# A change to a kernel

A Trainium2 kernel in raw Bass. Each change is traced through the code before it is run; then its result is given, and at the end why.

## The inputs

From the reference program:

~~~python
kernel_name = 'mk_adj_resnorm_d4_adj_r2_6dda3e'
~~~

The reference program's inputs, by name, type and shape:

~~~text
x: float32 [8, 1024, 128]
adj: int32 [8, 1024, 1024]
L0_gnn_W_a: float32 [128, 128]
L0_gnn_bias: float32 [1, 128]
L1_gnn_W: float32 [128, 128]
L1_gnn_b: float32 [128]
L1_gnn_a: float32 [64, 1]
L2_gnn_W: float32 [128, 128]
L2_gnn_a: float32 [256, 1]
L3_gnn_W: float32 [128, 128]
L3_gnn_a: float32 [256, 1]
~~~

## The kernel

This version passes the check below. Parts that the changes do not touch are left out, as marked.

~~~python
import concourse.bass as bass
from concourse import mybir
from concourse.alu_op_type import AluOpType as ALU
from contextlib import ExitStack
F32 = mybir.dt.float32
BF16 = mybir.dt.bfloat16
I32 = mybir.dt.int32
ACT = mybir.ActivationFunctionType
AX = mybir.AxisListType
MAXIMUM = bass.bass_isa.ReduceOp.max
class Signal:
    def __init__(self, semaphore, per_round):
        self.sem, self.per_round = semaphore, per_round
    def at(self, rnd, k):
        return self.sem, rnd * self.per_round + k + 1
def graph_attention_stack(nc, x_in, adj_in, w0_in, bias0_in, w1_in, b1_in, a1_in, w2_in, a2_in, w3_in, a3_in, out):
    B, N, F = x_in.shape
    P = 128
    NT = N // P
    HALF = 512
    SLOTS = 2
    ROUNDS = B // SLOTS
# ... lines 23 to 25 left out
    MASKED = -float(2 ** 53)
    HEADS = {1: 4, 2: 1, 3: 1}
    DH = {l: F // HEADS[l] for l in HEADS}
    W = {0: w0_in, 1: w1_in, 2: w2_in, 3: w3_in}
    UNITS = [(1, s, h) for s in range(SLOTS) for h in range(HEADS[1])] + [(l, s, 0) for l in (2, 3) for s in range(SLOTS)]
    NU = len(UNITS)
    PREPS = [(l, s) for l in (1, 2, 3) for s in range(SLOTS)]
    NU1 = SLOTS * HEADS[1]
# ... lines 34 to 38 left out
    C1 = DH[1] + 1
    PARTS = 3
    BLOCKS_PER_BANK = 3
    x_v = x_in.rearrange("b (t p) f -> b p t f", p=P)
    out_v = out.rearrange("b (t p) f -> b p t f", p=P)
    adj_v = adj_in.rearrange("b (t p) m -> b t p m", p=P)
    ctx = ExitStack()
    with ctx:
        def sb(name, shape, dt=F32):
            return ctx.enter_context(nc.sbuf_tensor(name, shape, dt))
# ... lines 49 to 61 left out
        minus_half = sb("minus_half", [P, NT])
# ... lines 63 to 68 left out
        v1 = [sb(f"v1_{s}", [P, NT, PARTS, HEADS[1], 2 * C1], BF16) for s in range(SLOTS)]
        v = [v1[s][:, :, :, :, :].rearrange("p t a k c -> p (t a k c)")[:, 0:NT * 2 * (F + 1)].bitcast(F32).rearrange("p (t c) -> p t c", t=NT)
             for s in range(SLOTS)]
        v_rest = [sb(f"v_rest{i}", [P, NT, HEADS[1], C1]) for i in range(2)]
# ... lines 73 to 78 left out
        tmp = [sb(f"tmp{s}", [P, NT, F]) for s in range(SLOTS)]
# ... lines 80 to 87 left out
        top = sb("top", [P, NL0])
# ... lines 89 to 94 left out
        h_mean = [sb(f"h_mean{s}", [P, F]) for s in range(SLOTS)]
# ... lines 96 to 101 left out
        e_w = [sb(f"e_w{s}", [P, NT, 4]) for s in range(SLOTS)]
        d_w = [sb(f"d_w{s}", [P, NT, 4]) for s in range(SLOTS)]
        den = [sb(f"den{i}", [P, NT]) for i in range(2)]
# ... lines 105 to 110 stand in the diff
        scores_ps = [banks(0, 2), banks(2, 2)]
        probT_ps = banks(4, 2)
        av_ps = ps[:, 6, 0:F]
        maskT_ps = ps[:, 7, :].bitcast(BF16)
        prep_ps = {p: banks(0, 2) if p == (1, 0) else banks(6, 2) for p in PREPS}
        PREP_BANKS = {(1, 0): (2, 3, 7), (1, 1): (6, 7, 4), (2, 0): (6, 7, 4), (2, 1): (2, 3, 5), (3, 0): (0, 1, 4), (3, 1): (2, 3, 5)}
        UNIT_BANKS = {u: (0, 1) if u % 2 == 0 else (2, 3) for u in range(NU1)}
        UNIT_BANKS |= {u: (0, 1, 4) if u % 2 == 0 else (2, 3, 5) for u in range(NU1, NU)}
        PER_BANK = {1: 4, 2: 3, 3: 3}
        COLS = {1: 2 * C1, 2: F + 1, 3: F + 1}
        LINK_BANKS = (4, 5)
        LINK_GROUPS = [(0, 3, 4), (3, 3, 5), (6, 2, 4)]
        def unit_block(u, it):
            l = UNITS[u][0]
            b, i = divmod(it, PER_BANK[l])
            return ps[:, UNIT_BANKS[u][b], i * COLS[l]:(i + 1) * COLS[l]]
# ... lines 127 to 134 left out
        def bank_groups(u):
            l = UNITS[u][0]
            for b, first in enumerate(range(0, NT, PER_BANK[l])):
                n = min(PER_BANK[l], NT - first)
                yield first, n, ps[:, UNIT_BANKS[u][b], 0:n * COLS[l]].rearrange("p (t c) -> p t c", c=COLS[l])
# ... lines 140 to 142 left out
        def signal(name, per_round):
            primed.append(Signal(sem(name), per_round))
            return primed[-1]
        weights_in, zeroed, iota_done = sem("weights_in"), sem("zeroed"), sem("iota_done")
# ... lines 147 to 153 stand in the diff
        xT_done = signal("xT_done", SLOTS + len(PREPS))
        xT_made = signal("xT_made", SLOTS + len(PREPS))
        xw_done = signal("xw_done", SLOTS)
# ... lines 157 to 165 left out
        h_done = signal("h_done", len(PREPS))
        h_made = signal("h_made", 2 * SLOTS)
        mean_made = signal("mean_made", len(PREPS))
# ... lines 169 to 174 left out
        rows_done = signal("rows_done", len(PREPS))
        rows_read = signal("rows_read", len(PREPS))
        g_wide_made = signal("g_wide_made", NU1)
        g_spread = signal("g_spread", len(PREPS) - SLOTS)
        signs_made = signal("signs_made", NU1 * NT)
        compared_made = signal("compared_made", NU1 * NT)
        compared_used = signal("compared_used", NU1 * NT)
        links_done = signal("links_done", 2 * SLOTS)
        links_made = signal("links_made", 2 * SLOTS)
        product_made = signal("product_made", 2 * SLOTS)
        high_made = signal("high_made", 2 * SLOTS)
        rest_made = signal("rest_made", 2 * SLOTS)
        middle_made = signal("middle_made", 2 * SLOTS)
        v1_made = signal("v1_made", 2 * SLOTS)
# ... lines 189 to 194 stand in the diff
        x_raised = signal("x_raised", 3 * SLOTS)
        z_exp = signal("z_exp", 3 * SLOTS)
# ... lines 197 to 224 stand in the diff
                  + prepare(2, 1)[:3] + tiles("weights", 8, 3, 6) + tiles("weigh", 8, 3, 6) + prepare(2, 1)[3:]
                  + tiles("weights", 8, 6, 8) + tiles("weigh", 8, 6, 8)
                  + tiles("weights", 9, 0, 8) + tiles("weigh", 9, 0, 8)
                  + [("read", 8), ("exp_z", 2, 0), ("residual", 2, 0), ("norm", 2, 0)] + prepare(3, 0)
                  + [("read", 9), ("exp_z", 2, 1), ("residual", 2, 1)] + tiles("weights", 10, 0, 2) + tiles("weigh", 10, 0, 2)
                  + [("norm", 2, 1)] + prepare(3, 1)[:3] + tiles("weights", 10, 2, 5) + tiles("weigh", 10, 2, 5) + prepare(3, 1)[3:]
                  + tiles("weights", 10, 5, 8) + tiles("weigh", 10, 5, 8)
# ... lines 232 to 238 stand in the diff
                sp.sem_inc(s.sem, 1)
            for l in W:
                sp.dma_start(w[l][:, 0:F], W[l]).then_inc(weights_in, 16)
            sp.dma_start(bias0[:, :], bias0_in.broadcast_to([P, F])).then_inc(weights_in, 16)
            sp.dma_start(b1[:, :], b1_in.rearrange("(a f) -> a f", a=1).broadcast_to([P, F])).then_inc(weights_in, 16)
            sp.dma_start(b1_col[:, :], b1_in.rearrange("(f a) -> f a", a=1)).then_inc(weights_in, 16)
            sp.wait_ge(zeroed, 1)
            D1 = DH[1]
            for k in range(HEADS[1]):
                rows = slice(k * D1, (k + 1) * D1)
                sp.dma_start(a_row[1][rows, k * D1:k * D1 + 1], a1_in[0:D1, :]).then_inc(weights_in, 16)
                sp.dma_start(a_col[1][rows, k:k + 1], a1_in[D1:2 * D1, :]).then_inc(weights_in, 16)
            sp.dma_start(a_col[2][:, :], a2_in[0:F, :]).then_inc(weights_in, 16)
            sp.dma_start(a_row[2][:, :], a2_in[F:2 * F, :]).then_inc(weights_in, 16)
# ... lines 253 to 268 stand in the diff
            T = nc.tensor
            pe.wait_ge(weights_in, 16 * WEIGHT_DMAS)
            pe.wait_ge(iota_done, 3)
# ... lines 272 to 287 left out
            with pe.Fori(0, ROUNDS) as rnd:
                def scores(n):
                    s, it = divmod(n, NT)
# ... lines 291 to 325 left out
                def prep_transpose(l, s):
                    i = PREPS.index((l, s))
                    pe.wait_ge(*x_made.at(rnd, 2 * (l - 1) + s + 1))
# ... lines 329 to 338 left out
                def prep_features(l, s):
# ... lines 340 to 346 left out
                    else:
                        pe.wait_ge(*unit_read.at(rnd, (None, None, None, NU1, NU1 + 1, NU1 + 2)[i]))
                    for first, n, dst in prep_groups(l, s):
                        for k in range(n):
                            last = T.matmul(dst[:, k, :], xT[s][:, (first + k) * P:(first + k + 1) * P], w[l][:, :], start=True, stop=True)
                    pe.wait_ge(*x_sum_made.at(rnd, i + 1))
                    T.matmul(mean_block(l, s), x_sum_wide[s][:, :], w[l][:, 0:F], start=True, stop=True).then_inc(h_done.sem, 1)
                def prep_rows(l, s):
                    i = PREPS.index((l, s))
# ... lines 356 to 358 left out
                        pe.wait_ge(*(h_made if l == 1 else v_made).at(rnd, 2 if l == 1 else 1))
                        if l == 2:
                            pe.wait_ge(*h_made.at(rnd, 3))
# ... lines 362 to 374 stand in the diff
                                for part in range(PARTS):
# ... lines 376 to 383 stand in the diff
                        pe.wait_ge(*unit_read.at(rnd, u - 1))
                    elif u == 1:
                        pe.wait_ge(*top_made.at(rnd, NL0))
                    for jt in range(NT):
                        q = u * NT + jt
                        pe.wait_ge(*compared_made.at(rnd, q + 1))
                        for it in range(NT):
                            for part in range(PARTS):
                                first = jt == 0 and part == 0 and it % PER_BANK[1] == 0
                                last = T.matmul(unit_block(u, it), compared[:, q % CRING, it * P:(it + 1) * P], v1[s][:, jt, part, k, :],
                                                start=first, stop=(jt == NT - 1 and part == PARTS - 1), skip_group_check=True)
                        last.then_inc(compared_used.sem, 1)
                        for f, a in after.get(jt, []):
                            f(*a)
                def weigh(u, jt):
                    l, s, k = UNITS[u]
                    if jt == 0:
                        pe.wait_ge(*v_made.at(rnd, u - NU1 + 1))
                        if l == 2:
                            pe.wait_ge(*h_made.at(rnd, SLOTS + s + 1))
                        pe.wait_ge(*mean_made.at(rnd, PREPS.index((l, s)) + 1))
                        if u == NU1:
                            pe.wait_ge(*unit_read.at(rnd, NU1 - 1))
# ... lines 407 to 409 left out
                    for it in range(NT):
                        first = jt == 0 and it % PER_BANK[l] == 0
# ... lines 412 to 414 left out
                for s in range(SLOTS):
                    pe.wait_ge(*x_in_done[s].at(rnd, 16))
                    if s == 0:
                        pe.wait_ge(*unit_read.at(rnd, 0))
# ... lines 419 to 424 left out
                for n in range(NL0 + 3):
# ... lines 426 to 428 left out
                    if 2 <= n < NL0 + 2:
                        transpose_probs(n - 2)
                    if n >= 3:
# ... lines 432 to 447 stand in the diff
                        steps[name](*args)
        @block.vector
        def _(dve):
            V = nc.vector
# ... lines 452 to 455 left out
            V.memset(minus_half[:, :], -0.5).then_inc(zeroed, 1)
            dve.wait_ge(weights_in, 16 * WEIGHT_DMAS)
            dve.wait_ge(zeroed, 1)
            V.tensor_scalar(b1_wide, ones[:, :], b1_col[:, 0:1], None, ALU.mult).then_inc(setup_dve, 1)
# ... lines 460 to 469 left out
            with dve.Fori(0, ROUNDS) as rnd:
                steps = [0]
                def chained(instruction):
                    steps[0] += 1
                    instruction.then_inc(dve_step.sem, 1)
                    dve.wait_ge(*dve_step.at(rnd, steps[0]))
                def make_mask(n):
# ... lines 477 to 480 left out
                    V.tensor_scalar(mask[:, n % MRING, :], raw[:, n % 2, :], 0.0, MASKED, ALU.is_le, ALU.mult).then_inc(mask_made.sem, 1)
                def row_top(n):
# ... lines 483 to 487 left out
                    V.tensor_scalar(neg_top[:, n:n + 1], top[:, n:n + 1], -1.0, None, ALU.mult).then_inc(top_made.sem, 1)
                def normalise0(n):
# ... lines 490 to 492 left out
                    V.scalar_tensor_tensor(out=z[n // NT][:, n % NT, :], in0=av_ps, scalar=inv_total[:, n:n + 1], in1=bias0[:, :],
                                           op0=ALU.mult, op1=ALU.add).then_inc(z0_made.sem, 1)
                def residual(l, s):
# ... lines 496 to 498 left out
                    else:
                        dve.wait_ge(*x_raised.at(rnd, SLOTS * (l - 1) + s + 1))
                    if l > 1:
                        dve.wait_ge(*unit_read.at(rnd, UNITS.index((l, s, 0)) + 1))
# ... lines 503 to 505 left out
                    else:
                        chained(V.scalar_tensor_tensor(out=x[s][:, :, :], in0=z[s][:, :, :], scalar=0.0, in1=x[s][:, :, :], op0=ALU.max, op1=ALU.add))
                        dve.wait_ge(*z_exp.at(rnd, EXP_INDEX[l, s] + 1))
                        if l == 0:
                            chained(V.tensor_scalar(tmp[s][:, :, :], tmp[s][:, :, :], 1.0, -1.0, ALU.min, ALU.add))
                            chained(V.tensor_tensor(x[s][:, :, :], tmp[s][:, :, :], x[s][:, :, :], ALU.add))
                        else:
                            chained(V.scalar_tensor_tensor(out=x[s][:, :, :], in0=tmp[s][:, :, :], scalar=1.0, in1=x[s][:, :, :], op0=ALU.min, op1=ALU.add))
                    for it in range(NT):
                        last = V.bn_stats(stats[s][:, it, :], x[s][:, it, :])
                    chained(last)
                    dve.sem_inc(dve_passed, 1)
                    for it in range(NT):
# ... lines 519 to 524 stand in the diff
                    last.then_inc(x_made.sem, 1)
                def terms(l, s):
                    i, H = PREPS.index((l, s)), HEADS[l]
                    dve.wait_ge(*h_done.at(rnd, i + 1))
                    for first, n, src in prep_groups(l, s):
                        if l == 1:
                            last = V.tensor_tensor(t[s][:, first:first + n, :], src[:, :, F:F + 2 * H], b1_t[:, :].rearrange("p (a h) -> p a h", a=1).broadcast_to([P, n, 2 * H]), ALU.add)
                        else:
                            last = V.tensor_copy(t[s][:, first:first + n, 0:1], src[:, :, F:F + 1])
                    chained(last)
                    V.tensor_reduce(t_top[s][:, 0:H], t[s][:, :, 0:H].rearrange("p t h -> p h t"), AX.X, ALU.max).then_inc(t_made.sem, 1)
                    if l == 1:
                        for first, n, src in prep_groups(l, s):
                            last = V.tensor_tensor(h[s][:, first:first + n, :], src[:, :, 0:F], b1[:, :].rearrange("p (a f) -> p a f", a=1).broadcast_to([P, n, F]), ALU.add)
                        last.then_inc(h_made.sem, 1)
                        dve.wait_ge(*h_made.at(rnd, s + 1))
                def mean(l, s):
                    i = PREPS.index((l, s))
                    dve.wait_ge(*h_done.at(rnd, i + 1))
                    if l == 1:
                        made = V.scalar_tensor_tensor(out=h_mean[s][:, :], in0=mean_block(l, s), scalar=1.0 / N, in1=b1[:, :], op0=ALU.mult, op1=ALU.add)
# ... lines 546 to 551 stand in the diff
                    wide_max = t_max[s][:, 0:H].rearrange("p (a h) -> p a h", a=1).broadcast_to([P, NT, H])
                    if l == 1:
                        chained(V.tensor_tensor(t_off[s][:, :, H:2 * H], t[s][:, :, H:2 * H], wide_max, ALU.add))
                        V.tensor_scalar(t_off[s][:, :, H:2 * H], t_off[s][:, :, H:2 * H], 0.0, None, ALU.max)
                    V.tensor_tensor(t_off[s][:, :, 0:H], t[s][:, :, 0:H], wide_max, ALU.subtract).then_inc(t_off_made.sem, 1)
                def values(l, s):
                    i = PREPS.index((l, s))
                    dve.wait_ge(*ed_made.at(rnd, i + 1))
                    if l == 1:
                        h4 = h[s][:, :, :].rearrange("p t (k d) -> p t k d", k=HEADS[1])
                        for i, weight in enumerate((ed_w[s], d_w[s])):
                            if s == 1:
                                dve.wait_ge(*v1_made.at(rnd, i + 1))
                            V.tensor_copy(v_rest[i][:, :, :, DH[1]:C1], weight[:, :, :].rearrange("p t (k a) -> p t k a", a=1))
                            V.tensor_tensor(v_rest[i][:, :, :, 0:DH[1]], h4,
                                            weight[:, :, :].rearrange("p t (k a) -> p t k a", a=1).broadcast_to([P, NT, HEADS[1], DH[1]]),
                                            ALU.mult).then_inc(product_made.sem, 1)
                        return
                    for first, n, src in prep_groups(l, s):
                        V.tensor_tensor(v[s][:, first:first + n, 0:F], src[:, :, 0:F], d_w[s][:, first:first + n, 0:1].broadcast_to([P, n, F]), ALU.mult)
                    V.tensor_copy(v[s][:, :, F:F + 1], d_w[s][:, :, 0:1]).then_inc(v_made.sem, 1)
                def read1(u):
# ... lines 574 to 583 left out
                    last.then_inc(unit_read.sem, 1)
                    dve.wait_ge(*unit_read.at(rnd, u + 1))
                    chained(V.scalar_tensor_tensor(out=den[0][:, :], in0=empty[s][:, :], scalar=float(N), in1=merged[:, :, DH[1]], op0=ALU.mult, op1=ALU.add))
                    chained(V.reciprocal(den[0][:, :], den[0][:, :]))
                    z_part = V.tensor_tensor(z[s][:, :, k * DH[1]:(k + 1) * DH[1]], merged[:, :, 0:DH[1]],
                                             den[0][:, :].rearrange("p (t a) -> p t a", a=1).broadcast_to([P, NT, DH[1]]), ALU.mult)
                    if k == HEADS[1] - 1:
                        z_part.then_inc(z1_made.sem, 1)
                def read(u):
                    l, s, k = UNITS[u]
                    if l == 1:
                        return read1(u)
                    dve.wait_ge(*weights_used.at(rnd, (u - NU1 + 1) * NT))
                    sums = den[u % 2]
                    for first, n, src in bank_groups(u):
# ... lines 599 to 610 stand in the diff
                        dve.wait_ge(*g_spread.at(rnd, u - NU1 + 1))
                        dve.wait_ge(*ed_made.at(rnd, PREPS.index((l, s)) + 1))
                    q = (u - NU1) * NT + jt
                    if q >= RING:
                        dve.wait_ge(*weights_used.at(rnd, q - RING + 1))
                    elif q >= RING - CRING // 2:
                        dve.wait_ge(*compared_used.at(rnd, NU1 * NT))
                    elif q < SRING // 2:
# ... lines 619 to 625 stand in the diff
                    if n + 1 < NL0:
                        make_mask(n + 1)
                    if n < NL0:
# ... lines 629 to 631 left out
                    for name, *args in L0_TAIL.get(n, []):
                        if name in TAIL_STEPS:
                            TAIL_STEPS[name](*args)
                for u in range(NU1):
                    l, s, k = UNITS[u]
# ... lines 637 to 656 left out
        def _(act):
            S = nc.scalar
            with act.Fori(0, ROUNDS) as rnd:
                def copy_xT(i, s, src):
                    act.wait_ge(*xT_done.at(rnd, i + 1))
                    if i < SLOTS:
                        act.wait_ge(*weights_used.at(rnd, 0))
                        S.activation(xT[s][:, :], src, ACT.Copy).then_inc(xT_made.sem, 1)
                    else:
                        S.activation(xT[s][:, :], src, ACT.Copy, accum_out=x_sum[s][:, 0:1]).then_inc(xT_made.sem, 1)
                        act.wait_ge(*xT_made.at(rnd, i + 1))
                        S.activation(x_sum_wide[s][:, :], ones[:, :], ACT.Copy, scale=x_sum[s][:, 0:1]).then_inc(x_sum_made.sem, 1)
                def copy_adjT(n):
                    act.wait_ge(*maskT_done.at(rnd, n + 1))
                    s, it = divmod(n, NT)
                    S.activation(adjT[s][:, :, it * P:(it + 1) * P], maskT_ps.rearrange("p (t i) -> p t i", t=NT), ACT.Copy,
                                 bias=1.0, scale=-1.0 / MASKED).then_inc(adjT_made.sem, 1)
                def positive(n):
# ... lines 675 to 677 left out
                    S.activation(pos[n % 2], scores_ps[n % 2], ACT.Relu, scale=1.0 / SLOPE0 - 1.0).then_inc(pos_made.sem, 1)
                def exponential(n):
# ... lines 680 to 682 left out
                    S.activation(prob[n % 2], pos[n % 2], ACT.Exp, bias=neg_top[:, n:n + 1], accum_out=total[:, n:n + 1]).then_inc(prob_made.sem, 1)
                def copy_probT(n):
                    act.wait_ge(*probT_done.at(rnd, n + 1))
# ... lines 686 to 696 stand in the diff
                def offsets(l, s):
                    act.wait_ge(*t_off_made.at(rnd, PREPS.index((l, s)) + 1))
                    H = HEADS[l]
                    if l == 1:
                        S.activation(ed_w[s][:, :, 0:H], t_off[s][:, :, 0:H], ACT.Exp)
                    else:
                        S.activation(e_w[s][:, :, 0:H], t_off[s][:, :, 0:H], ACT.Exp, scale=1.0 - SLOPE)
# ... lines 704 to 715 stand in the diff
                        for first, n, src in prep_groups(l, s):
                            last = S.activation(h[s][:, first:first + n, :], src[:, :, 0:F], ACT.Copy, bias=-1.0)
                        last.then_inc(h_made.sem, 1)
                def spread(l, s):
                    i = PREPS.index((l, s))
                    act.wait_ge(*rows_done.at(rnd, i + 1))
                    if l == 1:
                        act.wait_ge(*g_wide_made.at(rnd, HEADS[1] * s))
                        S.activation(g_rows[:, :], prep_ps[l, s], ACT.Identity, bias=b1_s[:, 0:1]).then_inc(rows_read.sem, 1)
                    else:
                        u = UNITS.index((l, s, 0))
                        act.wait_ge(*t_max_made.at(rnd, i + 1))
                        if u - GRING < NU1:
                            act.wait_ge(*signs_made.at(rnd, (u - GRING + 1) * NT))
                        else:
                            act.wait_ge(*weights_made.at(rnd, (u - GRING - NU1 + 1) * NT))
                        S.activation(g_wide[:, u % GRING, :], prep_ps[l, s], ACT.Relu, bias=t_max[s][:, 0:1]).then_inc(rows_read.sem, 1)
                        act.wait_ge(*rows_read.at(rnd, i + 1))
                        S.activation(g_wide[:, u % GRING, :], g_wide[:, u % GRING, :], ACT.Exp, scale=-(1.0 - SLOPE)).then_inc(g_spread.sem, 1)
                def sign(u, jt):
# ... lines 736 to 744 left out
                    S.activation(signs[:, q % SRING, :], g_wide[:, u % GRING, :], ACT.Sign, bias=t[s][:, jt, k:k + 1]).then_inc(signs_made.sem, 1)
                def copy_links(s, half):
                    act.wait_ge(*links_done.at(rnd, 2 * s + half + 1))
                    if s == 1 and half == 0:
                        act.wait_ge(*unit_read.at(rnd, HEADS[1]))
# ... lines 750 to 756 stand in the diff
                    act.wait_ge(*xw_done.at(rnd, s + 1))
                    S.activation(h[s][:, :, :], banks(4 + 2 * s, 2).rearrange("p (t f) -> p t f", f=F), ACT.Copy, scale=SLOPE0).then_inc(xw_made.sem, 1)
                for n in range(NL0 + 3):
# ... lines 760 to 767 left out
                    for name, *args in L0_TAIL.get(n, []):
                        if name in TAIL_STEPS:
                            TAIL_STEPS[name](*args)
# ... lines 771 to 778 stand in the diff
                for name, *args in FINISH:
                    if name in TAIL_STEPS:
                        TAIL_STEPS[name](*args)
        @block.gpsimd
        def _(pool):
            G = nc.gpsimd
            G.memset(ident[:, :], 0.0)
            G.memset(identb[:, :], 0.0).then_inc(iota_done, 1)
            pool.wait_ge(iota_done, 1)
            G.affine_select(out=ident[:, :], in_=ident[:, :], compare_op=ALU.not_equal, fill=1.0, base=0, pattern=[[-1, P]],
                            channel_multiplier=1).then_inc(iota_done, 1)
            G.affine_select(out=identb[:, :], in_=identb[:, :], compare_op=ALU.not_equal, fill=1.0, base=0, pattern=[[-1, P]],
                            channel_multiplier=1).then_inc(iota_done, 1)
            with pool.Fori(0, ROUNDS) as rnd:
                steps = [0]
                def chained(instruction):
                    steps[0] += 1
                    instruction.then_inc(pool_step.sem, 1)
                    pool.wait_ge(*pool_step.at(rnd, steps[0]))
                def top(l, s):
                    pool.wait_ge(*t_made.at(rnd, PREPS.index((l, s)) + 1))
                    pool.sem_inc(pool_passed, 1)
                    H = HEADS[l]
                    G.partition_all_reduce(t_max[s][:, 0:H], t_top[s][:, 0:H], P, MAXIMUM).then_inc(t_max_made.sem, 1)
                    pool.wait_ge(*t_max_made.at(rnd, PREPS.index((l, s)) + 1))
                    pool.sem_inc(pool_passed, 1)
                def wide(u):
                    l, s, k = UNITS[u]
                    pool.wait_ge(*g_wide_made.at(rnd, u))
                    pool.wait_ge(*rows_read.at(rnd, PREPS.index((l, s)) + 1))
                    if u >= GRING:
                        pool.wait_ge(*signs_made.at(rnd, (u - GRING + 1) * NT))
                    pool.sem_inc(pool_passed, 1)
                    G.partition_broadcast(g_wide[:, u % GRING, :], g_rows[k * DH[1]:k * DH[1] + 1, :]).then_inc(g_wide_made.sem, 1)
                    pool.wait_ge(*g_wide_made.at(rnd, u + 1))
# ... lines 814 to 829 stand in the diff
                    pool.sem_inc(pool_passed, 1)
# ... lines 831 to 853 stand in the diff
                            TAIL_STEPS[name](*args)
                for u in range(NU1):
                    for jt in sorted(TAIL[u]):
                        for name, *args in TAIL[u][jt]:
                            if name in TAIL_STEPS:
                                TAIL_STEPS[name](*args)
                for name, *args in FINISH:
                    if name in TAIL_STEPS:
                        TAIL_STEPS[name](*args)
                assert steps[0] == POOL_STEPS, steps[0]
# ... lines 864 to 880 left out
~~~

## The check

Each version is built for the chip and then run in the instruction-level simulator with its race detector on. The run must end, and the outputs must be finite and agree with the reference within bounds. A version can fail by a data race, a semaphore race, a deadlock, NaN or inf, wrong values, a read of memory that it has not written, or a refusal by the build. The simulator fills memory that was never written with NaN and refuses most reads of bytes that still belong to an earlier tile.

## Change 1, to the kernel above

~~~diff
--- before.py
+++ after.py
@@ -105,6 +105,8 @@
         stats = [sb(f"stats{s}", [P, NT, 6]) for s in range(SLOTS)]
         mean_var = [sb(f"mean_var{s}", [P, NT, 2]) for s in range(SLOTS)]
         rstd = [sb(f"rstd{s}", [P, NT]) for s in range(SLOTS)]
+        shift = [sb(f"shift{s}", [P, NT]) for s in range(SLOTS)]
+        mean_exp = [sb(f"mean_exp{s}", [P, F]) for s in range(SLOTS)]
         ps = ctx.enter_context(nc.psum_tensor("ps", [P, 8, HALF], F32))
         def banks(a, n):
             return ps[:, a:a + n, :].rearrange("p b c -> p (b c)")
@@ -147,7 +149,7 @@
         setup_pe, setup_dve = sem("setup_pe"), sem("setup_dve")
         x_in_done = [signal(f"x_in_done{s}", 16) for s in range(SLOTS)]
         adj_in_done = [signal(f"adj_in_done{i}", 16 * NL0 // 2) for i in range(2)]
-        out_done = signal("out_done", 16 * SLOTS)
+        out_done = [signal(f"out_done{s}", 16) for s in range(SLOTS)]
         mask_made = signal("mask_made", NL0)
         maskT_done = signal("maskT_done", NL0)
         adjT_made = signal("adjT_made", NL0)
@@ -189,6 +191,9 @@
         g_nat_made = signal("g_nat_made", SLOTS)
         weights_made = signal("weights_made", (NU - NU1) * NT)
         weights_used = signal("weights_used", (NU - NU1) * NT)
+        inv_made = signal("inv_made", NU - NU1)
+        mean_exp_made = signal("mean_exp_made", NU - NU1)
+        mean_elu_made = signal("mean_elu_made", NU - NU1)
         unit_read = signal("unit_read", NU)
         z1_made = signal("z1_made", SLOTS)
         filled = signal("filled", 3 * SLOTS)
@@ -197,28 +202,31 @@
         var_made = signal("var_made", 4 * SLOTS)
         rstd_made = signal("rstd_made", 4 * SLOTS)
         x_made = signal("x_made", 4 * SLOTS)
-        ACT_STEPS, POOL_STEPS, DVE_STEPS = 0, 4 * SLOTS, 106
+        ACT_STEPS, POOL_STEPS, DVE_STEPS = 0, 4 * SLOTS + 2 * 2 * SLOTS, 106
         dve_step, pool_step = signal("dve_step", DVE_STEPS), signal("pool_step", POOL_STEPS)
         EXP_INDEX = {(0, 0): 0, (0, 1): 1, (2, 0): 2, (2, 1): 3, (3, 0): 4, (3, 1): 5}
         dve_passed, pool_passed = sem("dve_passed"), sem("pool_passed")
         block = ctx.enter_context(nc.Block())
         TAIL = {
-            0: {0: [("wide", 1)], 1: [("exp_z", 0, 1), ("residual", 0, 1)], 4: [("norm", 0, 1)]},
-            1: {0: [("wide", 2)], 1: [("read", 0)], 3: [("transpose", 1, 1), ("terms", 1, 1), ("top", 1, 1)], 5: [("offsets", 1, 1), ("values", 1, 1), ("parts", 1, 1), ("mean", 1, 1), ("fill", 1, 1)]},
-            2: {0: [("wide", 3)], 1: [("read", 1), ("spread", 1, 1)]},
-            3: {0: [("wide", 4)], 1: [("read", 2)]},
-            4: {0: [("wide", 5)], 1: [("read", 3)], 3: [("residual", 1, 0)], 5: [("norm", 1, 0)]},
-            5: {0: [("wide", 6)], 1: [("read", 4)]},
-            6: {0: [("wide", 7)], 1: [("read", 5)], 3: [("transpose", 2, 0), ("terms", 2, 0), ("top", 2, 0)],
-                5: [("offsets", 2, 0), ("values", 2, 0), ("mean", 2, 0), ("fill", 2, 0)]},
-            7: {1: [("read", 6), ("parts", 2, 0), ("spread", 2, 0)]},
+            0: {0: [("wide", 1)], 1: [("middle", 1, 0), ("lowest", 1, 0), ("fill", 1, 0)], 3: [("exp_z", 0, 1), ("residual", 0, 1)],
+                6: [("norm", 0, 1)], 7: [("links", 0, 0)]},
+            1: {0: [("wide", 2)], 2: [("links", 0, 1)], 4: [("read", 0)], 5: [("transpose", 1, 1)], 7: [("terms", 1, 1), ("top", 1, 1)]},
+            2: {0: [("wide", 3)], 1: [("offsets", 1, 1), ("values", 1, 1), ("mean", 1, 1), ("high", 1, 1), ("rest", 1, 1)], 3: [("read", 1)],
+                6: [("middle", 1, 1), ("lowest", 1, 1)]},
+            3: {0: [("spread", 1, 1), ("wide", 4)], 1: [("fill", 1, 1)], 3: [("read", 2)]},
+            4: {0: [("wide", 5)], 3: [("read", 3), ("residual", 1, 0)], 6: [("norm", 1, 0), ("links", 1, 0)]},
+            5: {0: [("wide", 6)], 2: [("links", 1, 1)], 4: [("read", 4), ("transpose", 2, 0)]},
+            6: {0: [("wide", 7)], 3: [("read", 5), ("terms", 2, 0), ("top", 2, 0)],
+                5: [("offsets", 2, 0), ("values", 2, 0), ("mean", 2, 0)]},
+            7: {0: [("parts", 2, 0), ("mean_exp", 2, 0), ("mean_elu", 2, 0), ("fill", 2, 0)], 2: [("spread", 2, 0)], 3: [("read", 6)]},
         }
         L0_TAIL = {11: [("exp_z", 0, 0)], 12: [("residual", 0, 0)], 13: [("norm", 0, 0)],
                    16: [("transpose", 1, 0), ("terms", 1, 0), ("top", 1, 0)],
-                   17: [("offsets", 1, 0), ("values", 1, 0), ("parts", 1, 0), ("mean", 1, 0), ("fill", 1, 0)], 18: [("spread", 1, 0), ("wide", 0)]}
+                   17: [("spread", 1, 0), ("wide", 0), ("offsets", 1, 0), ("values", 1, 0), ("mean", 1, 0)], 18: [("high", 1, 0), ("rest", 1, 0)]}
         def prepare(l, s):
             return [("transpose", l, s), ("features", l, s), ("rows", l, s), ("terms", l, s), ("top", l, s), ("offsets", l, s),
-                    ("spread", l, s), ("values", l, s), ("mean", l, s), ("parts", l, s), ("fill", l, s)]
+                    ("spread", l, s), ("values", l, s), ("mean", l, s), ("parts", l, s), ("mean_exp", l, s),
+                    ("mean_elu", l, s), ("fill", l, s)]
         def tiles(name, u, first, end):
             return [(name, u, jt) for jt in range(first, end)]
         FINISH = ([("read", 7), ("residual", 1, 1)] + tiles("weights", 8, 0, 3) + tiles("weigh", 8, 0, 3) + [("norm", 1, 1)]
@@ -232,7 +240,6 @@
                   + tiles("weights", 11, 0, 8) + tiles("weigh", 11, 0, 8)
                   + [("read", 10), ("exp_z", 3, 0), ("residual", 3, 0), ("norm", 3, 0)]
                   + [("read", 11), ("exp_z", 3, 1), ("residual", 3, 1), ("norm", 3, 1)])
-        LINK_AT = (6, 7)
         @block.sync
         def _(sp):
             for s in primed:
@@ -253,16 +260,18 @@
             sp.dma_start(a_row[3][:, :], a3_in[0:F, :]).then_inc(weights_in, 16)
             sp.dma_start(a_col[3][:, :], a3_in[F:2 * F, :]).then_inc(weights_in, 16)
             with sp.Fori(0, ROUNDS) as rnd:
-                for s in range(SLOTS):
-                    sp.wait_ge(*out_done.at(rnd, 0))
-                    sp.dma_start(x[s][:, :, :], x_v[rnd * SLOTS + s, :, :, :]).then_inc(x_in_done[s].sem, 16)
                 for n in range(NL0):
                     sp.wait_ge(*mask_made.at(rnd, max(0, n - 1)))
                     sp.dma_start(raw[:, n % 2, :], adj_v[rnd * SLOTS + n // NT, n % NT, :, :]).then_inc(adj_in_done[n % 2].sem, 16)
+                    if n == 1:
+                        for s in range(SLOTS):
+                            sp.wait_ge(*out_done[s].at(rnd, 0))
+                            sp.dma_start(x[s][:, :, :], x_v[rnd * SLOTS + s, :, :, :]).then_inc(x_in_done[s].sem, 16)
                 for s in range(SLOTS):
                     sp.wait_ge(*x_made.at(rnd, 6 + s + 1))
-                    sp.dma_start(out_v[rnd * SLOTS + s, :, :, :], x[s][:, :, :]).then_inc(out_done.sem, 16)
-            sp.wait_ge(*out_done.at(0, ROUNDS * out_done.per_round))
+                    sp.dma_start(out_v[rnd * SLOTS + s, :, :, :], x[s][:, :, :]).then_inc(out_done[s].sem, 16)
+            for s in range(SLOTS):
+                sp.wait_ge(*out_done[s].at(0, ROUNDS * out_done[s].per_round))
         WEIGHT_DMAS = 7 + 2 * HEADS[1] + 4
         @block.tensor
         def _(pe):
@@ -362,13 +371,13 @@
                     for c in range(N // HALF):
                         last = T.matmul(prep_ps[l, s][:, c * HALF:(c + 1) * HALF], w_row[l][:, :], xT[s][:, c * HALF:(c + 1) * HALF], start=True, stop=True)
                     last.then_inc(rows_done.sem, 1)
-                def link(s):
+                def link(s, half):
                     pe.wait_ge(*v1_made.at(rnd, 2 * s + 2))
                     pe.wait_ge(*adjT_made.at(rnd, (s + 1) * NT))
                     if s == 0:
                         pe.wait_ge(*probT_made.at(rnd, NL0))
-                    for first, n, bank in LINK_GROUPS:
-                        if first == 6:
+                    for first, n, bank in (LINK_GROUPS[2:] if half else LINK_GROUPS[:2]):
+                        if half:
                             pe.wait_ge(*links_made.at(rnd, 2 * s + 1))
                         for i in range(n):
                             for jt in range(NT):
@@ -376,8 +385,7 @@
                                     last = T.matmul(ps[:, bank, i * HEADS[1] * C1:(i + 1) * HEADS[1] * C1],
                                                     adjT[s][:, jt, (first + i) * P:(first + i + 1) * P], v1[s][:, jt, part, :, C1:2 * C1],
                                                     start=(jt == 0 and part == 0), stop=(jt == NT - 1 and part == PARTS - 1))
-                        if first > 0:
-                            last.then_inc(links_done.sem, 1)
+                    last.then_inc(links_done.sem, 1)
                 def unit1(u, after):
                     l, s, k = UNITS[u]
                     if u >= 2:
@@ -432,16 +440,14 @@
                         weigh_x(n - 3)
                     for step in {15: [prep_transpose], 16: [prep_features, prep_rows]}.get(n, []):
                         step(1, 0)
-                link(0)
-                unit1(0, {7: [(prep_transpose, (1, 1))]})
-                unit1(1, {2: [(prep_features, (1, 1))], 6: [(prep_rows, (1, 1))]})
-                unit1(2, {})
+                unit1(0, {2: [(link, (0, 0))], 5: [(link, (0, 1))], 7: [(prep_transpose, (1, 1))]})
+                unit1(1, {4: [(prep_features, (1, 1))]})
+                unit1(2, {2: [(prep_rows, (1, 1))]})
                 unit1(3, {})
-                link(1)
-                unit1(4, {})
-                unit1(5, {7: [(prep_transpose, (2, 0))]})
-                unit1(6, {2: [(prep_features, (2, 0))], 6: [(prep_rows, (2, 0))]})
-                unit1(7, {})
+                unit1(4, {2: [(link, (1, 0))], 7: [(link, (1, 1))]})
+                unit1(5, {2: [(prep_transpose, (2, 0))]})
+                unit1(6, {1: [(prep_features, (2, 0))]})
+                unit1(7, {0: [(prep_rows, (2, 0))]})
                 steps = {"weigh": weigh, "transpose": prep_transpose, "features": prep_features, "rows": prep_rows}
                 for name, *args in FINISH:
                     if name in steps:
@@ -519,6 +525,8 @@
                         last = V.bn_aggr(mean_var[s][:, it, :], stats[s][:, it, :])
                     last.then_inc(var_made.sem, 1)
                 def norm(l, s):
+                    if l >= 2:
+                        return
                     dve.wait_ge(*rstd_made.at(rnd, 2 * l + s + 1))
                     for it in range(NT):
                         last = V.tensor_scalar(x[s][:, it, :], x[s][:, it, :], mean_var[s][:, it, 0:1], rstd[s][:, it:it + 1], ALU.subtract, ALU.mult)
@@ -546,6 +554,12 @@
                     else:
                         made = V.tensor_scalar(h_mean[s][:, :], mean_block(l, s), 1.0 / N, None, ALU.mult)
                     made.then_inc(mean_made.sem, 1)
+                def mean_elu(l, s):
+                    u = UNITS.index((l, s, 0)) - NU1
+                    dve.wait_ge(*mean_exp_made.at(rnd, u + 1))
+                    chained(V.tensor_scalar(mean_exp[s][:, :], mean_exp[s][:, :], 1.0, -1.0, ALU.min, ALU.add))
+                    V.scalar_tensor_tensor(out=h_mean[s][:, :], in0=h_mean[s][:, :], scalar=0.0, in1=mean_exp[s][:, :],
+                                           op0=ALU.max, op1=ALU.add).then_inc(mean_elu_made.sem, 1)
                 def offsets(l, s):
                     i, H = PREPS.index((l, s)), HEADS[l]
                     dve.wait_ge(*t_max_made.at(rnd, i + 1))
@@ -599,12 +613,19 @@
                         last = V.scalar_tensor_tensor(out=sums[:, first:first + n], in0=empty[s][:, first:first + n], scalar=float(N),
                                                       in1=src[:, :, F], op0=ALU.mult, op1=ALU.add)
                     chained(last)
-                    chained(V.reciprocal(sums[:, :], sums[:, :]))
-                    dve.wait_ge(*filled.at(rnd, PREPS.index((l, s)) + 1))
-                    for it in range(NT):
-                        last = V.scalar_tensor_tensor(out=z[s][:, it, :], in0=unit_block(u, it)[:, 0:F], scalar=sums[:, it:it + 1], in1=tmp[s][:, it, :],
-                                                      op0=ALU.mult, op1=ALU.add)
-                    last.then_inc(unit_read.sem, 1)
+                    V.reciprocal(sums[:, :], sums[:, :]).then_inc(inv_made.sem, 1)
+                def rest(l, s):
+                    if s == 0:
+                        for i in range(2):
+                            dve.wait_ge(*high_made.at(rnd, i + 1))
+                            V.tensor_tensor(v_rest[i][:, :, :, :], v_rest[i][:, :, :, :], v1[s][:, :, 0, :, i * C1:(i + 1) * C1],
+                                            ALU.subtract).then_inc(rest_made.sem, 1)
+                def lowest(l, s):
+                    if s == 0:
+                        for i in range(2):
+                            dve.wait_ge(*middle_made.at(rnd, i + 1))
+                            V.tensor_tensor(v1[s][:, :, 2, :, i * C1:(i + 1) * C1], v_rest[i][:, :, :, :], v1[s][:, :, 1, :, i * C1:(i + 1) * C1],
+                                            ALU.subtract).then_inc(v1_made.sem, 1)
                 def weights(u, jt):
                     l, s, k = UNITS[u]
                     if jt == 0:
@@ -619,7 +640,7 @@
                         dve.wait_ge(*compared_made.at(rnd, NU1 * NT))
                     V.scalar_tensor_tensor(out=ring[:, (q + CRING // 2) % RING, :], in0=g_wide[:, u % GRING, :], scalar=e_w[s][:, jt, 0:1],
                                            in1=adjT[s][:, jt, :], op0=ALU.max, op1=ALU.mult).then_inc(weights_made.sem, 1)
-                TAIL_STEPS = {"residual": residual, "norm": norm, "terms": terms, "mean": mean,
+                TAIL_STEPS = {"residual": residual, "norm": norm, "terms": terms, "mean": mean, "mean_elu": mean_elu, "rest": rest, "lowest": lowest,
                               "offsets": offsets, "values": values, "read": read, "weights": weights}
                 make_mask(0)
                 for n in range(NL0 + 3):
@@ -686,11 +707,29 @@
                     if n >= 2:
                         act.wait_ge(*av_done.at(rnd, n - 1))
                     S.activation(probT[n % 2], probT_ps, ACT.Copy).then_inc(probT_made.sem, 1)
+                def read(u):
+                    l, s, k = UNITS[u]
+                    if l > 1:
+                        act.wait_ge(*inv_made.at(rnd, u - NU1 + 1))
+                        for it in range(NT):
+                            last = S.activation(z[s][:, it, :], unit_block(u, it)[:, 0:F], ACT.Copy, scale=den[u % 2][:, it:it + 1])
+                        last.then_inc(unit_read.sem, 1)
+                def norm(l, s):
+                    if l > 1:
+                        act.wait_ge(*rstd_made.at(rnd, SLOTS * l + s + 1))
+                        for it in range(NT):
+                            last = S.activation(x[s][:, it, :], x[s][:, it, :], ACT.Identity, scale=rstd[s][:, it:it + 1], bias=shift[s][:, it:it + 1])
+                        last.then_inc(x_made.sem, 1)
+                def mean_exponential(l, s):
+                    act.wait_ge(*mean_made.at(rnd, PREPS.index((l, s)) + 1))
+                    S.activation(mean_exp[s][:, :], h_mean[s][:, :], ACT.Exp).then_inc(mean_exp_made.sem, 1)
                 def exp_z(l, s):
                     if l == 0:
                         act.wait_ge(*z0_made.at(rnd, (s + 1) * NT))
                     else:
                         act.wait_ge(*unit_read.at(rnd, UNITS.index((l, s, 0)) + 1))
+                        act.wait_ge(*filled.at(rnd, PREPS.index((l, s)) + 1))
+                        act.wait_ge(*x_raised.at(rnd, PREPS.index((l, s)) + 1))
                     S.activation(tmp[s][:, :, :], z[s][:, :, :], ACT.Exp).then_inc(z_exp.sem, 1)
                 def transposed(l, s):
                     copy_xT(SLOTS + PREPS.index((l, s)), s, prep_ps[l, s])
@@ -704,12 +743,16 @@
                     S.activation(d_w[s][:, :, 0:H], t_off[s][:, :, 0:H], ACT.Exp, scale=SLOPE).then_inc(ed_made.sem, 1)
                     if l == 1:
                         S.activation(g_nat[s][:, :, 0:H], t_off[s][:, :, H:2 * H], ACT.Exp, scale=-(1.0 - SLOPE)).then_inc(g_nat_made.sem, 1)
+                def part(l, s, k):
+                    made, waited = ((high_made, product_made), (middle_made, rest_made))[k]
+                    for i in range(2):
+                        act.wait_ge(*waited.at(rnd, 2 * s + i + 1))
+                        S.activation(v1[s][:, :, k, :, i * C1:(i + 1) * C1], v_rest[i][:, :, :, :], ACT.Copy).then_inc(made.sem, 1)
+                def high(l, s):
+                    part(l, s, 0)
+                def middle(l, s):
+                    part(l, s, 1)
                 def parts(l, s):
-                    if l == 1:
-                        for made, waited, part in ((high_made, product_made, 0), (middle_made, rest_made, 1)):
-                            for i in range(2):
-                                act.wait_ge(*waited.at(rnd, 2 * s + i + 1))
-                                S.activation(v1[s][:, :, part, :, i * C1:(i + 1) * C1], v_rest[i][:, :, :, :], ACT.Copy).then_inc(made.sem, 1)
                     if l == 2:
                         act.wait_ge(*v_made.at(rnd, s + 1))
                         act.wait_ge(*mean_made.at(rnd, SLOTS + s + 1))
@@ -750,7 +793,8 @@
                     for first, n, bank in (LINK_GROUPS[2:] if half else LINK_GROUPS[:2]):
                         last = S.activation(linked[:, first:first + n, :], ps[:, bank, 0:n * HEADS[1] * C1].rearrange("p (t c) -> p t c", t=n), ACT.Copy)
                     last.then_inc(links_made.sem, 1)
-                TAIL_STEPS = {"exp_z": exp_z, "transpose": transposed, "offsets": offsets, "parts": parts, "spread": spread}
+                TAIL_STEPS = {"exp_z": exp_z, "transpose": transposed, "offsets": offsets, "parts": parts, "spread": spread,
+                              "links": copy_links, "high": high, "middle": middle, "read": read, "norm": norm, "mean_exp": mean_exponential}
                 for s in range(SLOTS):
                     copy_xT(s, s, scores_ps[s])
                 for s in range(SLOTS):
@@ -771,8 +815,6 @@
                 for u in range(NU1):
                     for jt in range(NT):
                         sign(u, jt)
-                        if UNITS[u][2] == 0 and jt in (LINK_AT[0], LINK_AT[1]):
-                            copy_links(UNITS[u][1], LINK_AT.index(jt))
                         for name, *args in TAIL[u].get(jt, []):
                             if name in TAIL_STEPS:
                                 TAIL_STEPS[name](*args)
@@ -814,16 +856,20 @@
                     pool.sem_inc(pool_passed, 1)
                 def fill(l, s):
                     i = PREPS.index((l, s))
-                    pool.wait_ge(*mean_made.at(rnd, i + 1))
+                    if l == 1:
+                        pool.wait_ge(*mean_made.at(rnd, i + 1))
+                    else:
+                        pool.wait_ge(*mean_elu_made.at(rnd, i - SLOTS + 1))
                     G.tensor_tensor(tmp[s][:, :, :], h_mean[s][:, :].rearrange("p (a f) -> p a f", a=1).broadcast_to([P, NT, F]),
                                     empty[s][:, :].rearrange("p (t a) -> p t a", a=1).broadcast_to([P, NT, F]), ALU.mult).then_inc(filled.sem, 1)
                     pool.wait_ge(*filled.at(rnd, i + 1))
-                    if l == 1:
-                        raised = G.tensor_tensor(x[s][:, :, :], x[s][:, :, :], tmp[s][:, :, :], ALU.add)
-                    elif l == 2:
+                    raised = G.tensor_tensor(x[s][:, :, :], x[s][:, :, :], tmp[s][:, :, :], ALU.add)
+                    if l > 1:
+                        chained(raised)
+                    if l == 2:
                         pool.wait_ge(*h_made.at(rnd, SLOTS + s + 1))
                         raised = G.tensor_tensor(x[s][:, :, :], x[s][:, :, :], h[s][:, :, :], ALU.add)
-                    else:
+                    elif l == 3:
                         raised = G.tensor_tensor(x[s][:, :, :], x[s][:, :, :], ones[:, :].rearrange("p (a f) -> p a f", a=1).broadcast_to([P, NT, F]), ALU.subtract)
                     raised.then_inc(x_raised.sem, 1)
                     pool.wait_ge(*x_raised.at(rnd, i + 1))
@@ -831,23 +877,31 @@
                 def residual(l, s):
                     pool.wait_ge(*var_made.at(rnd, 2 * l + s + 1))
                     pool.sem_inc(pool_passed, 1)
+                    if l > 1:
+                        G.tensor_scalar(shift[s][:, :], mean_var[s][:, :, 0], -1.0, None, ALU.mult)
                     chained(G.tensor_scalar(rstd[s][:, :], mean_var[s][:, :, 1], EPS, None, ALU.add))
-                    G.tensor_tensor(rstd[s][:, :], rstd[s][:, :], minus_half[:, :], ALU.pow).then_inc(rstd_made.sem, 1)
+                    made = G.tensor_tensor(rstd[s][:, :], rstd[s][:, :], minus_half[:, :], ALU.pow)
+                    if l > 1:
+                        chained(made)
+                        made = G.tensor_tensor(shift[s][:, :], shift[s][:, :], rstd[s][:, :], ALU.mult)
+                    made.then_inc(rstd_made.sem, 1)
                     pool.wait_ge(*rstd_made.at(rnd, 2 * l + s + 1))
                     pool.sem_inc(pool_passed, 1)
-                def values(l, s):
-                    if l == 1:
+                def rest(l, s):
+                    if s == 1:
                         for i in range(2):
                             pool.wait_ge(*high_made.at(rnd, 2 * s + i + 1))
                             G.tensor_tensor(v_rest[i][:, :, :, :], v_rest[i][:, :, :, :], v1[s][:, :, 0, :, i * C1:(i + 1) * C1],
                                             ALU.subtract).then_inc(rest_made.sem, 1)
+                def lowest(l, s):
+                    if s == 1:
                         for i in range(2):
                             pool.wait_ge(*middle_made.at(rnd, 2 * s + i + 1))
                             G.tensor_tensor(v1[s][:, :, 2, :, i * C1:(i + 1) * C1], v_rest[i][:, :, :, :], v1[s][:, :, 1, :, i * C1:(i + 1) * C1],
                                             ALU.subtract).then_inc(v1_made.sem, 1)
                         pool.wait_ge(*v1_made.at(rnd, 2 * s + 2))
                         pool.sem_inc(pool_passed, 1)
-                TAIL_STEPS = {"top": top, "values": values, "wide": wide, "fill": fill, "residual": residual}
+                TAIL_STEPS = {"top": top, "rest": rest, "lowest": lowest, "wide": wide, "fill": fill, "residual": residual}
                 for n in range(NL0 + 3):
                     for name, *args in L0_TAIL.get(n, []):
                         if name in TAIL_STEPS:
~~~

### Trace

1. The diff in order.
 - New buffers `shift[s]` [P, NT] and `mean_exp[s]` [P, F].
 - `out_done` becomes one signal per slot.
 - New signals `inv_made`, `mean_exp_made` and `mean_elu_made`. `POOL_STEPS` becomes 16; `DVE_STEPS` stays 106.
 - `TAIL`, `L0_TAIL` and `prepare` are rescheduled: `links`, `high`, `rest`, `middle`, `lowest` become separate steps. `LINK_AT` goes.
 - SP: the x loads move to after the second raw load.
 - PE: `link(s)` becomes `link(s, half)` and is called from inside `unit1` through `after`.
 - DVE: `norm` returns for l >= 2. `mean_elu`, `rest` and `lowest` are new. `read` ends at the reciprocal.
 - ACT: gains `read`, `norm` and `mean_exponential`; `exp_z` gains two waits; `parts` is split.
 - Pool: `fill`, `residual`, `rest` and `lowest` change.

2. Space: `shift` is 2 × 32 bytes and `mean_exp` is 2 × 4F bytes per partition. With F at about 128 the growth is near 1 KiB. The total cannot be formed, since many buffers are left out.

3. Step counts. DVE loses `chained(V.reciprocal(...))` for four units and gains one chained instruction in `mean_elu` for four, so 106 holds. Pool had 8 from `residual`. It gains 4 from `chained(made)` and 4 from `chained(raised)`, giving 16 = 8 + 2·2·2. Both agree.

4. SP. Can the raw loads overtake the previous round? At n = 0 and 1 the wait is `mask_made.at(rnd, 0)`, which is every mask of the earlier round, so `raw` is free. The x loads wait for `out_done[s].at(rnd, 0)`; in round 0 the priming increment meets it. SP reaches n = 2 without needing x first, and mask 0 needs only adjacency. No cycle, and each store now has its own semaphore.

5. Layer 2 and 3 reads. DVE sums PSUM column F, does `chained(last)`, then the reciprocal increments `inv_made`. ACT waits `inv_made.at(rnd, u - NU1 + 1)` before it reads the same banks, so the two engines do not meet in a bank. ACT writes `z[s]` and increments `unit_read`; DVE `residual` waits for `unit_read` before reading z. Is z[0] still being read by layer 1 when unit 8 is read? DVE issues `read(8)` after `residual(1, 1)`, so `inv_made` is later than both residuals. Ordered.

6. `tmp[s]`: Pool `fill` writes it and adds it to x; ACT `exp_z` overwrites it. The line `act.wait_ge(*x_raised.at(rnd, PREPS.index((l, s)) + 1))` closes that. For an empty row z is 0, its ELU is 0, and x receives `elu(h_mean)`. The arithmetic agrees with the old form.

7. `h_mean`: ACT reads it after `mean_made`. DVE rewrites it after `mean_exp_made`, and Pool reads it after `mean_elu_made`. The next `mean(3, s)` follows `residual(2, s)`, which waits `x_raised`. Closed.

8. `shift` and `rstd`: Pool's negation, add, pow and multiply work on matching partitions. `chained(made)` precedes the multiply, and `rstd_made` follows it. ACT reads after `rstd_made`. The later rewrite is reached only through a DVE residual that waits on ACT's later `unit_read`. Per-partition `scale` and `bias` are legal for an ACTIVATE with `Identity`, as here.

9. `x_made` is now incremented by DVE for layers 0 and 1 and by ACT for 2 and 3. ACT's first one follows `rstd_made` 5, which follows `var_made` from DVE after `norm(1, 1)`. The increments are ordered.

10. Now the moved link call. Formerly PE ran `link(0)` before `unit1(0, ...)`, and `link` begins with `pe.wait_ge(*v1_made.at(rnd, 2 * s + 2))`. Now `unit1(0, {2: [(link, (0, 0))], ...})` runs the link after jt = 2. Who orders `v1[0]` before unit 0's own matmuls? The waits in `unit1` are `unit_read` for u >= 2, `top_made` for u == 1, and per tile `compared_made.at(rnd, q + 1)`. For u = 0 only the last applies. The body is printed in full, with no `v1_made` wait.

11. Can `compared_made` carry the order? At jt = 0 PE needs only the first comparison, then runs `for part in range(PARTS)` over `v1[s][:, jt, part, k, :]`, so parts 0, 1 and 2 are read at once.
 - Part 0 is written by ACT in `high`, at `L0_TAIL[18]`, before ACT issues `sign(0, 0)`. Sign feeds the comparison, so this part is ordered.
 - Part 1 is written by ACT in `middle`, at `TAIL[0][1]`. ACT's loop runs `sign(u, jt)` and then the tail, so `middle` follows `sign(0, 1)`. The first comparison depends on `sign(0, 0)` only.
 - Part 2 is written by DVE in `lowest`, also at `TAIL[0][1]`, after `middle_made`. DVE's unit loop is partly left out, but the entry is keyed to unit 0, tile 1. Part 1 fails on ACT's printed loop alone.

12. Run by hand, round 0. ACT: sign 0, sign 1, middle i = 0, middle i = 1. DVE: compare 0 raises `compared_made` to 2 with its priming. PE's wait at(0, 1) = 2 passes, and its second matmul reads `v1[0][:, 0, 1, 0, :]`. ACT's write to those bytes has no semaphore path to that read in either direction. The overview page of the Trainium skill says that engines run in parallel and synchronise only through semaphores. The `v1_made` wait in `link(0, 0)` comes three tiles too late. In round 0 the early read would also find part 1 unwritten, unless setup lines that are left out fill it; in later rounds the bytes hold the aliased `v`.

13. Unit 4 has the same gap: `link(1, 0)` runs after its jt = 2. `v1[1]` part 2 comes from Pool's `lowest(1, 1)` at `TAIL[2][6]`. Unit 4 waits `unit_read` 3, from DVE, and the comparison. Pool then does `fill(1, 1)` and `wide(4)`, which feeds the signs of unit 4, and Pool waits `v1_made` before them. So slot 1 is ordered by that chain; slot 0 has none.

14. Does `link(0, 1)` deadlock? It waits for `links_made` from ACT after `sign(0, 7)`, while PE has used six comparisons. ACT needs nothing later from PE on the printed lines. The prep waits for bank 4 are left out; nothing is concluded there.

15. Weighing: the unordered access to `v1[0]` between PE in unit 0 and the writers in `middle` and `lowest` exists on every schedule and every round. The unwritten read is a symptom of the same gap and depends on timing. The forecast is a data race, with a read of unwritten memory or NaN as the rival first report.

Verdict before the run: it fails with a data race (chance of passing: 4 in 100).

### Result

The version read memory that it had not written, or went out of bounds.

~~~text
RuntimeError: Attempt to read data for sbuf tensor v1_0 (id: 38) accessed memory that's uninitialized
~~~

## Trying a fix

Steps 10 to 12 found this fault. The tensor `v1_0` in the message is `v1[0]`, read by unit 0 before `middle` and `lowest` write parts 1 and 2. `unit1` must wait for `v1_made` before a slot's first unit; this also makes slot 1's order explicit.

~~~diff
--- before.py
+++ after.py
@@ -393,4 +393,6 @@
                     elif u == 1:
                         pe.wait_ge(*top_made.at(rnd, NL0))
+                    if k == 0:
+                        pe.wait_ge(*v1_made.at(rnd, 2 * s + 2))
                     for jt in range(NT):
                         q = u * NT + jt
~~~

The second slot increment follows all three parts, so units 0 and 4 read finished values. The printed writers need signs and comparisons but no matmul of the waiting unit, so a deadlock is unlikely if the comparison ring holds the first tiles. No count or space changes. The remaining risk is a second fault hidden behind this one, such as a bank wait left out of view around the moved links. Chance of passing: 86 in 100.

The patched version passed the check.

The run confirms that the wait orders `v1[0]` before unit 0 and that no deadlock follows; the patched version was not run on a chip. It cures the fault. Unit 0's first matmuls can no longer overlap `middle` and `lowest`, while the moved links stay inside the units. For unit 4 the wait repeats an order that `wide(4)` already carried. The same wait before the call `unit1(0, ...)` would also serve.

## Why change 1 failed

The rule is in the Trainium skill's overview page: engines run in parallel and synchronise only through semaphores, so a read of bytes that another engine writes needs a semaphore path from each write, by the reader's own wait or by a chain of waits. In the passing kernel `link(0)` and `link(1)` ran before `unit1(0, ...)` and `unit1(4, ...)`, and their own wait covered those units too. By the rule a chip could be harmed, multiplying stale bytes (not run).

The trace in hindsight. Steps 10 to 12 reach the cause; step 15 picks the wrong label. It calls the unwritten read "a symptom of the same gap" and ranks the race first. That assumed the detector speaks before the memory check. Here the reader comes first: by its count PE needs one comparison, while `middle` stands behind `sign(0, 1)` and `rest_made`, and `lowest` behind `middle_made`. In round 0 the simulator can refuse the read before any conflicting write exists, and step 12 already had that fact.

Step 13 has a small slip: it puts `fill(1, 1)` before `wide(4)`, but `TAIL[3]` has `wide` at tile 0 and `fill` at tile 1. Its chain still runs through the `v1_made` wait at the end of Pool's `lowest`, then `wide(4)`. Step 8 is too narrow for `rstd`: Pool also rewrites it for layer 0 of the next round, where DVE's `residual` waits for ACT's `z_exp` and not for `unit_read`; the order holds all the same. Steps 3 and 4 recount correctly: 106, 16, and a priming increment of 1. The patched version passed, so no second fault stood behind this one in the check.

To carry over. When a call is moved later, list its waits and check which neighbouring instructions relied on them; if in the simulator a reader like this matmul runs ahead of the first write to its bytes in round 0, expect the uninitialised-read report before a race report.
